# A change to a kernel

A Trainium2 kernel in raw Bass. Each change is traced through the code before it is run; then its result is given, and at the end why.

## The inputs

From the reference program:

~~~python
kernel_name = 'mk_xattn_seq_d2_seqx_r8_058e45'
~~~

The reference program's inputs, by name, type and shape:

~~~text
x: float32 [8, 256, 128]
ctx_1024: float32 [8, 512, 128]
mask_BxS2_bf1: bool [8, 512]
L0_xattn_swq: float32 [128, 128]
L0_xattn_sbq: float32 [128]
L0_xattn_swk: float32 [128, 128]
L0_xattn_sbk: float32 [128]
L0_xattn_swv: float32 [128, 128]
L0_xattn_sbv: float32 [128]
L0_xattn_swo: float32 [128, 128]
L0_xattn_sbo: float32 [128]
L0_xattn_cwq: float32 [128, 128]
L0_xattn_cbq: float32 [128]
L0_xattn_cwk: float32 [128, 128]
L0_xattn_cbk: float32 [128]
L0_xattn_cwv: float32 [128, 128]
L0_xattn_cbv: float32 [128]
L0_xattn_cwo: float32 [128, 128]
L0_xattn_cbo: float32 [128]
L0_xattn_w1: float32 [128, 512]
L0_xattn_b1: float32 [512]
L0_xattn_w2: float32 [512, 128]
L0_xattn_b2: float32 [128]
L0_xattn_g1: float32 [128]
L0_xattn_be1: float32 [128]
L0_xattn_g2: float32 [128]
L0_xattn_be2: float32 [128]
L0_xattn_g3: float32 [128]
L0_xattn_be3: float32 [128]
L1_xattn_Wq: float32 [128, 128]
L1_xattn_Wk: float32 [128, 128]
L1_xattn_Wv: float32 [128, 128]
L1_xattn_Wo: float32 [128, 128]
L1_xattn_g_q: float32 [128]
L1_xattn_g_c: float32 [128]
L1_xattn_g_out: float32 [128]
~~~

## The kernel

This version passes the check below. Parts that the changes do not touch are left out, as marked.

~~~python
from contextlib import ExitStack
import numpy as np
import concourse.bass as bass
from concourse import mybir
ALU = mybir.AluOpType
ACT = mybir.ActivationFunctionType
AX = mybir.AxisListType
F32 = mybir.dt.float32
BF16 = mybir.dt.bfloat16
U8 = mybir.dt.uint8
U32 = mybir.dt.uint32
B, LQ, LK, D, H, FF, WIN = 8, 256, 512, 128, 16, 512, 64
DH = D // H
P = 128
QT = LQ // P
CT_N = LK // P
BLK = WIN
NBLK = LQ // BLK
PAD = BLK
SCALE = float(DH) ** -0.5
NEG = -1.0e30
CAP = 1.0e20
TINY = 1.0e-30
LN_EPS, RMS_EPS = 1e-5, 1e-6
QUADS = H // 4
PAIRS = (3, 2, 1)
NG = sum(PAIRS)
HALF = P // 2
LOCAL = H // 2
ROW_X = DH * NG
ROW_0 = ROW_X + 3
ROW_M = HALF - 3
STACKS = 3
KEYS = (LQ, LK, LK)
TILES = (QUADS, H, H)
MAXT = (QT * QUADS, QT * H, QT * H)
UNITS = 3 * B
class Unit:
    def __init__(self, index):
        self.index = index
        self.stage, self.batch = divmod(index, B)
        self.parity, self.stack = index % 2, index % STACKS
def unit(index):
    return Unit(index) if 0 <= index < UNITS else None
ACT_SMALL = ("XC", "Q", "K", "V", "A", "T", "H")
DVE_SMALL = ("B", "M0", "M1", "D", "O", "F")
FIRST_STEP = "XC Q K"
SECOND_STEP = "XC Q K X X V M0 X X B"
SELF = "S XC B3 S raw Q M1 K X D P0 X A S P1 X M0 O S X V P2"
LAST_SELF = ("X S XC X B3 X S raw Q X M1 D X P0 X K X S A X X P1 X S X M0 X O X X V X P2 X")
CROSS_FFN = ("X S XC X S B3 X S raw Q X S K M1 X H P0a X S D X P0b F X S X S A P1a X S sq0 O X S P1b X S V sq1 X S "
             "M0 P2a X S T sq2 X S P2b X S S P3a S")
CROSS = ("X S XC X S B3 X S raw Q X S K M1 X S P0a X S D X S P0b X S A P1a X S O X S P1b X S V sq0 X S M0 P2a "
         "X S sq1 X S P2b X S T sq2 X S P3a")
LAST_STEP = "B3 raw D A O"
ALL = (0, 1, 2, 3)
SQUARES_OF = {"sq0": (0, 1), "sq1": (2, 3), "sq2": (4, 5)}
class Step:
    def __init__(self, i):
        self.i = i
        self.main, self.nxt, self.n, self.ahead = unit(i), unit(i + 1), unit(i + 2), unit(i + 3)
        self.far = unit(i + 4)
        self.before, self.old = unit(i - 1), unit(i - 2)
        self.ffn, self.ffn_old = (u if u is not None and u.stage == 1 else None for u in (unit(i - 2), unit(i - 3)))
        self.items = [item for item in self.all_items() if item[1] is not None]
    def order(self):
        if self.i < 0:
            return FIRST_STEP if self.i == -2 else SECOND_STEP
        if self.main is None:
            return LAST_STEP
        if self.main.stage == 0:
            return SELF if self.nxt.stage == 0 else LAST_SELF
        return CROSS_FFN if self.ffn_old is not None else CROSS
    def unit_of(self, name):
        if name in ("XC", "Q", "K"):
            return self.n
        if name in ("V", "M0"):
            return self.nxt
        if name == "M1":
            return self.main
        if name in ("D", "A", "O"):
            return self.before
        if name == "B":
            return unit(0)
        return self.ffn if name == "T" else self.ffn_old
    def all_items(self):
        tile = pair = 0
        for name in self.order().split():
# ... lines 89 to 104 left out
            else:
                yield "act" if name in ACT_SMALL else "dve", self.unit_of(name), name
STEPS = [Step(i) for i in range(-2, UNITS + 1)]
def ring_places():
    act, dve = {}, {}
    for s in STEPS:
        for kind, u, what in s.items:
            if kind == "scores":
                act["S", u.index, what] = len(act)
            elif kind == "maxima":
                dve["X", u.index, 2 * what] = len(dve)
                dve["X", u.index, 2 * what + 1] = len(dve)
            elif kind == "act":
                act[what, u.index] = len(act)
            elif kind == "dve":
                dve[what, u.index] = len(dve)
    return act, dve
ACT_AT, DVE_AT = ring_places()
ACT_RING, DVE_RING = 2, 3
def values_before(u, quad=0, chunk=0):
    done = sum(4 if i < B else 8 for i in range(u.index))
    return done + (quad if u.stage == 0 else 2 * quad + chunk // 2)
def values_after(u):
    return values_before(u) + (4 if u.stage == 0 else 8)
STACK_LOADS = 16 * 4
def mask_loads(u):
    return 32 * ((u.index - u.stack) // STACKS - (2 * B + (u.stack - 2 * B) % STACKS - u.stack) // STACKS + 1)
def two_layer_kernel(nc, a, out):
    with ExitStack() as ctx:
        def sb(name, shape, dt=F32):
            return ctx.enter_context(nc.sbuf_tensor(name, shape, dt))
        def sem(name):
            return ctx.enter_context(nc.semaphore(name))
        aps = ctx.enter_context(nc.psum_tensor("aps", [P, ACT_RING, 1024], F32))
        dps = ctx.enter_context(nc.psum_tensor("dps", [P, DVE_RING, 512], F32))
        pv = ctx.enter_context(nc.psum_tensor("pv", [P, 512], F32))
# ... lines 141 to 162 left out
        nsq, nsum, nms, nrs = sb("nsq", [P, D]), sb("nsum", [P, 6]), sb("nms", [P, 6]), sb("nrs", [P, 6])
        minushalf, spare = sb("minushalf", [P, 8]), sb("spare", [P, 8])
        x2, x2b = sb("x2", [P, QT, D]), [sb(f"x2b{i}", [P, QT, D]) for i in range(2)]
        x2T = sb("x2T", [P, LQ])
        hT = sb("hT", [P, FF // P, LQ])
        class Norm:
            def __init__(self, name):
                self.y, self.z, self.zg = (sb(name + end, [P, QT, D]) for end in ("_y", "_z", "_zg"))
                self.bst, self.bag = sb(name + "_bst", [P, QT, 6]), sb(name + "_bag", [P, QT, 2])
                self.sq, self.ysum = sb(name + "_sq", [P, D]), sb(name + "_ysum", [P, QT])
                self.ms, self.rs = sb(name + "_ms", [P, QT]), sb(name + "_rs", [P, QT])
                self.summed, self.stats = sem(name + "_summed"), sem(name + "_stats")
                self.root, self.normed, self.scaled = sem(name + "_root"), sem(name + "_normed"), sem(name + "_scaled")
        attn_norm, ffn_norm = Norm("attn"), Norm("ffn")
        ident = sb("ident", [P, P])
        identb = sb("identb", [P, P], BF16)
# ... lines 179 to 193 left out
        b2b = rows[:, 2, :]
        gam = [rows[:, 3 + i, :] for i in range(4)]
        bet = [rows[:, 7 + i, :] for i in range(3)]
        kmu = sb("kmu", [B, LK], U8)
        kmask = sb("kmask", [B, LK], BF16)
        qd = nc.dram_tensor("q_parts", [P, NG, LQ], BF16).ap()
        kd = nc.dram_tensor("k_parts", [P, NG, LK], BF16).ap()
        kmd = nc.dram_tensor("key_mask_rows", [B, LK], BF16).ap()
        qd_rows = qd.rearrange("(h d) g q -> (d g) h q", d=DH)
        kd_rows = kd.rearrange("(h d) g q -> (d g) h q", d=DH)
        x_first, win_loaded, first_loaded = sem("x_first"), sem("win_loaded"), sem("first_loaded")
        masks_loaded, ffn_loaded = sem("masks_loaded"), sem("ffn_loaded")
        consts_loaded, x_loaded = sem("consts_loaded"), sem("x_loaded")
        stack_zeroed = [sem(f"stack_zeroed{i}") for i in range(STACKS)]
        stack_rows = [sem(f"stack_rows{i}") for i in range(STACKS)]
        mask_rows = [sem(f"mask_rows{i}") for i in range(STACKS)]
        zeros_loaded = [sem(f"zeros_loaded{i}") for i in range(STACKS)]
        mask_loaded, mask_made, mask_stored = sem("mask_loaded"), sem("mask_made"), sem("mask_stored")
        zero_set, pads_set, values_set, power_set = sem("zero_set"), sem("pads_set"), sem("values_set"), sem("power_set")
        split_set = sem("split_set")
        qk_weights, v_weights, bias_cols, bias_made = (sem("qk_weights"), sem("v_weights"), sem("bias_cols"),
                                                       sem("bias_made"))
        ctx_loaded = [sem("ctx_loaded0"), sem("ctx_loaded1")]
        squares_summed, means_made, inputs_normed = sem("squares_summed"), sem("means_made"), sem("inputs_normed")
        act_filled, act_emptied = sem("act_filled"), sem("act_emptied")
        dve_filled, dve_emptied = sem("dve_filled"), sem("dve_emptied")
        q_steps, k_steps = sem("q_steps"), sem("k_steps")
        q_stored, k_stored = sem("q_stored"), sem("k_stored")
        stacks_loaded = sem("stacks_loaded")
        m_steps = [sem("m_steps0"), sem("m_steps1")]
        mrows_loaded = [sem("mrows_loaded0"), sem("mrows_loaded1")]
        pv_done, raw_copied = sem("pv_done"), sem("raw_copied")
        den_steps = sem("den_steps")
        xb_ready, x_ready, x2_steps = sem("xb_ready"), sem("x_ready"), sem("x2_steps")
        out_stored = sem("out_stored")
        waits_passed = sem("waits_passed")
        SQUARES = QT + CT_N
        def alone(eng):
            eng.sem_inc(waits_passed, 1)
        def rows_in(g, first, last):
            return slice(HALF * g + first, HALF * g + last)
        def halves(t):
            return t.rearrange("p t (g l) -> p t g l", g=2)
        def by_halves(weights):
            return weights.rearrange("p (a b e) -> p b a e", b=2, e=2 * DH)
        def as_halves(weights):
            return weights.rearrange("p (b a e) -> p b a e", b=2, a=QUADS)
        def ctx_loads(u):
            return 16 * ((u.index - B) // 2 + 1)
        def in_cross(u):
            return u.index - B
        def in_last(u):
            return u.index - 2 * B
        def load_rows(eng):
            for g in range(2):
                eng.dma_start(kst[0][rows_in(g, ROW_M, HALF), :, :], a["c_ones"][:, 0:LOCAL, :]
                              ).then_inc(stack_rows[0], 16)
                eng.dma_start(qst[0][rows_in(g, ROW_X, ROW_0), :, :], a["c_ones"][:, 0:LOCAL, 0:LQ]
                              ).then_inc(stack_rows[0], 16)
                slopes = a["c_slopes"].rearrange("r (a b c) k -> r a b c k", b=2, c=2)
                for c in range(2):
                    eng.dma_start(kst[0][rows_in(g, ROW_X, ROW_0), :, PAD:PAD + LQ].rearrange(
# ... lines 256 to 261 left out
        def copy_rows(eng, i):
            for g in range(2):
                eng.dma_start(kst[i][rows_in(g, ROW_X, HALF), :, :], kst[0][rows_in(g, ROW_X, HALF), :, :]
                              ).then_inc(stack_rows[i], 16)
                eng.dma_start(qst[i][rows_in(g, ROW_X, ROW_0), :, :], qst[0][rows_in(g, ROW_X, ROW_0), :, :]
                              ).then_inc(stack_rows[i], 16)
        block = ctx.enter_context(nc.Block())
        def const_loads():
            yield wo[:, :, :], a["w_out"]
            yield rows[:, :, :], a["vectors"].rearrange("(o v) d -> o v d", o=1).to_broadcast([P, 10, D])
            yield pick[:, :], a["c_pick"]
        FIRST = 16 * 3
        CONSTS = 16 * len(list(const_loads()))
        STACK_ROWS = (16 * 10, 16 * 4, 16 * 4)
        @block.sync
        def _(sp):
# ... lines 278 to 287 left out
            def load_context(u):
                if u.index >= B + 2:
                    if u.stage == 1 or u.index - 2 < 2 * B:
                        sp.wait_ge(act_filled, ACT_AT["XC", u.index - 2] + 1)
                    else:
                        sp.wait_ge(inputs_normed, in_last(u) - 1)
                sp.dma_start(cin[u.parity][:, :, :], a["ctx_1024"][u.batch].rearrange("(t p) d -> p t d", p=P)
                             ).then_inc(ctx_loaded[u.parity], 16)
            def store_q(n):
                if n.index > 0:
                    sp.wait_ge(stacks_loaded, STACK_LOADS * n.index)
                sp.wait_ge(q_steps, 3 * n.index + 3)
                at = 0
                for count in PAIRS:
                    sp.dma_start(qd[:, at:at + count, :], qs[:, 0:count, :]).then_inc(q_stored, 16)
                    at += count
            def store_k(n):
                nk = KEYS[n.stage]
                sp.wait_ge(k_steps, 3 * n.index + 3)
                at = 0
                for part, count in enumerate(PAIRS):
                    sp.dma_start(kd[:, at:at + count, 0:nk], ks[:, part:part + 1, 0:nk].to_broadcast([P, count, nk])
                                 ).then_inc(k_stored, 16)
                    at += count
            def load_mask(n):
                if n.index >= STACKS:
                    old = unit(n.index - STACKS)
                    sp.wait_ge(act_filled, ACT_AT["S", old.index, TILES[old.stage] - 1] + 1)
                for g in range(2):
                    extra = kst[n.stack][rows_in(g, ROW_X, ROW_0), :, :]
                    if n.stage == 1 and n.batch < STACKS:
                        sp.dma_start(extra, a["c_zeros"]).then_inc(zeros_loaded[n.stack], 16)
                    elif n.stage == 2:
                        src = kmd[n.batch].rearrange("(o p k) -> o p k", o=1, p=1)
                        sp.dma_start(extra[0:1, :, :], src.to_broadcast([1, LOCAL, LK])
                                     ).then_inc(mask_rows[n.stack], 16)
            def load_stacks(n):
                nk = KEYS[n.stage]
                col = PAD if n.stage == 0 else 0
                k, q = kst[n.stack], qst[n.stack]
                if n.index < STACKS:
                    sp.wait_ge(stack_rows[n.stack], STACK_ROWS[n.stack])
                sp.wait_ge(q_stored, 48 * n.index + 48)
                for g in range(2):
                    sp.dma_start(q[rows_in(g, 0, ROW_X), :, :], qd_rows[:, LOCAL * g:LOCAL * g + LOCAL, :]
                                 ).then_inc(stacks_loaded, 16)
                sp.wait_ge(k_stored, 48 * n.index + 48)
                for g in range(2):
                    sp.dma_start(k[rows_in(g, 0, ROW_X), :, col:col + nk],
                                 kd_rows[:, LOCAL * g:LOCAL * g + LOCAL, 0:nk]).then_inc(stacks_loaded, 16)
            def store_out(u):
                sp.wait_ge(attn_norm.scaled, u.index + 1)
                sp.dma_start(out[u.batch].rearrange("(t p) d -> p t d", p=P), attn_norm.zg[:, :, :]
                             ).then_inc(out_stored, 16)
            def load_maxima(u, half):
                mine = slice(LOCAL // 2 * half, LOCAL // 2 * half + LOCAL // 2)
                sp.wait_ge(dve_emptied, DVE_AT[f"M{half}", u.index] + 1)
                for g in range(2):
                    sp.dma_start(qst[u.stack][rows_in(g, ROW_M, HALF), mine, :], mT[half][12 * g:12 * g + 12, :]
                                 ).then_inc(mrows_loaded[half], 16)
            for s in STEPS:
# ... lines 349 to 354 left out
                if s.i == 0:
                    sp.dma_start(w1[:, :], a["L0_xattn_w1"]).then_inc(ffn_loaded, 16)
                    sp.dma_start(w2[:, :, :], a["L0_xattn_w2"].rearrange("(f p) d -> p f d", p=P)
                                 ).then_inc(ffn_loaded, 16)
                    sp.dma_start(kmu[:, :], a["mask_BxS2_bf1"]).then_inc(mask_loaded, 16)
                if s.i == 2:
                    sp.wait_ge(mask_made, 1)
                    sp.dma_start(kmd, kmask[:, :]).then_inc(mask_stored, 16)
                if s.main is not None:
                    load_maxima(s.main, 1)
                if s.far is not None and s.far.stage > 0:
                    load_context(s.far)
                if s.n is not None:
                    if s.n.index == 2 * B:
                        sp.wait_ge(mask_stored, 16)
                    load_mask(s.n)
                    store_q(s.n)
                    store_k(s.n)
                early = s.i == -2 or s.i >= B
                if s.n is not None and early:
                    load_stacks(s.n)
                if s.nxt is not None:
                    load_maxima(s.nxt, 0)
                if s.n is not None and not early:
                    load_stacks(s.n)
                if s.old is not None and s.old.stage == 2:
                    store_out(s.old)
            store_out(unit(UNITS - 1))
            sp.wait_ge(out_stored, 16 * B)
        @block.tensor
        def _(pe):
            pe.wait_ge(x_first, 32)
            def act_entry(*key):
                at = ACT_AT[key]
                if at >= ACT_RING:
                    pe.wait_ge(act_emptied, at - ACT_RING + 1)
                return aps[:, at % ACT_RING, :]
            def dve_entry(*key):
                at = DVE_AT[key]
                if at >= DVE_RING:
                    pe.wait_ge(dve_emptied, at - DVE_RING + 1)
                return dps[:, at % DVE_RING, :]
            def one_hot(g):
                return identb[rows_in(g, 0, HALF), HALF * g:HALF * g + BLK]
            def scores(u, t):
                if t % (TILES[u.stage] // 2) == 0:
                    pe.wait_ge(mrows_loaded[t // (TILES[u.stage] // 2)], 32 * u.index + 32)
                dst = act_entry("S", u.index, t)
                k, q = kst[u.stack], qst[u.stack]
                if u.stage == 0:
                    for g in range(2):
                        nc.tensor.matmul(dst[:, 512 * g:512 * g + 512].rearrange("p (c q) -> p c q", q=BLK),
                                         band[rows_in(g, 0, HALF), :],
                                         one_hot(g).rearrange("p (o q) -> p o q", o=1).to_broadcast([BLK, 8, BLK]),
                                         start=True, stop=False, skip_group_check=True)
                    for j in range(2):
                        for c in range(NBLK):
# ... lines 412 to 427 left out
            def max_scores(u, n):
                if n == 0:
# ... lines 430 to 434 left out
                    if u.index == 0:
                        pe.wait_ge(masks_loaded, 32)
                    if u.stage == 1 and u.batch < STACKS:
                        pe.wait_ge(zeros_loaded[u.stack], 32)
                tile, four = n // 2 % QT, n // 4
# ... lines 440 to 484 left out
            def act_small(name, u):
# ... lines 486 to 488 left out
                if name == "XC":
# ... lines 490 to 496 left out
                    for t in range(QT):
                        src = xn[:, t, :] if s == 2 else xs[:, u.batch, t, :]
                        mm = nc.tensor.transpose(dst[:, t * P:(t + 1) * P], src, ident[:, :])
                    if s > 0:
# ... lines 501 to 503 left out
                elif name == "Q":
                    pe.wait_ge(act_emptied, ACT_AT["XC", u.index] + 1)
                    if u.batch == 0:
                        pe.wait_ge(qk_weights, 2 * s + 1)
                    mm = nc.tensor.matmul(dst[:, 0:LQ], w[f"q{s}"], x[:, PAD:], start=True, stop=True)
                elif name == "K":
                    pe.wait_ge(act_emptied, ACT_AT["XC", u.index] + 1)
                    if u.batch == 0:
                        pe.wait_ge(qk_weights, 2 * s + 2)
                    mm = nc.tensor.matmul(dst[:, 0:KEYS[s]], w[f"k{s}"], x[:, PAD:] if s == 0 else ct,
                                          start=True, stop=True)
                elif name == "V":
                    if u.index == 0:
                        pe.wait_ge(win_loaded, 16)
                        pe.wait_ge(pads_set, 2)
                    if u.batch == 0 and s == 2:
                        pe.wait_ge(v_weights, 1)
                    pe.wait_ge(act_emptied, ACT_AT["XC", u.index] + 1)
# ... lines 522 to 532 left out
                elif name == "H":
                    pe.wait_ge(act_emptied, ACT_AT["T", u.index] + 1)
                    if u.batch == 0:
                        pe.wait_ge(ffn_loaded, 32)
                    for f in range(FF // P):
# ... lines 538 to 574 left out
            for s in STEPS:
                for kind, u, what in s.items:
# ... lines 577 to 580 left out
                    elif kind == "values":
                        weighted_values(u, *what)
                    elif kind == "act":
                        act_small(what, u)
                    elif kind == "dve":
                        dve_small(what, u)
        @block.scalar
        def _(act):
            act.dma_start(identb[:, :], a["c_identb"]).then_inc(masks_loaded, 16)
            act.dma_start(band[:, :], a["c_mask_q"][:, 1, :]).then_inc(masks_loaded, 16)
            act.wait_ge(power_set, 1)
            nc.scalar.copy(spare[:, :], minushalf[:, :])
            for dst, src in const_loads():
                act.dma_start(dst, src).then_inc(consts_loaded, 16)
            def entry(*key):
                act.wait_ge(act_filled, ACT_AT[key] + 1)
                return aps[:, ACT_AT[key] % ACT_RING, :]
            def exponentials(u, t):
                src = entry("S", u.index, t)
                quad, part = (t, 0) if u.stage == 0 else (t // 4, t % 4)
                if part % 2 == 0 and u.index > 0:
                    old = unit(u.index - 1)
                    act.wait_ge(pv_done, values_before(old, quad, 0 if old.stage == 0 else 2 if u.stage == 0 else part) + 1)
                nc.scalar.activation(probs[:, quad, part * 1024:(part + 1) * 1024], src, ACT.Exp, scale=SCALE
                                     ).then_inc(act_emptied, 1)
            def take(name, u):
                s = u.stage
                src = entry(name, u.index)
                if name == "XC":
                    n = LQ if s == 0 else LQ + LK
                    nc.scalar.copy(xc[u.parity][:, PAD:PAD + n], src[:, 0:n]).then_inc(act_emptied, 1)
                elif name in ("Q", "K"):
                    n = LQ if name == "Q" else KEYS[s]
                    dst, parts, steps, stored = (qf, qs, q_steps, q_stored) if name == "Q" else (kf, ks, k_steps, k_stored)
                    if u.index == 0:
                        act.wait_ge(first_loaded, FIRST)
                    if u.index > 0:
                        act.wait_ge(steps, 3 * u.index)
                        act.wait_ge(stored, 48 * u.index)
                    for to in (dst[:, 0:n], parts[:, 0, 0:n]):
                        if s == 2:
                            ins = nc.scalar.copy(to, src[:, 0:n])
                        else:
                            col = 2 * s + (name == "K")
                            ins = nc.scalar.activation(to, src[:, 0:n], ACT.Identity, bias=qk_cols[:, col:col + 1])
                    ins.then_inc(act_emptied, 1)
                elif name == "V":
                    if u.index < 2:
                        act.wait_ge(values_set, 2)
                    else:
                        act.wait_ge(pv_done, values_after(unit(u.index - 2)))
                    for gg in range(2):
                        first = 4 * gg
                        ins = nc.scalar.copy(
                            vp[u.parity][:, :, :, :].rearrange("p c (r h) e -> p (c r) h e", r=2)
                            [:, :, first:first + 4, 16 * gg:16 * gg + DH],
                            src[:, 0:512].rearrange("p (c r h d) -> p (c r) h d", c=4, r=2, d=DH)
                            [:, :, first:first + 4, :])
                    ins.then_inc(act_emptied, 1)
                elif name == "A":
                    if u.index > 0:
                        act.wait_ge(dve_filled, DVE_AT["O", u.index - 1] + 1)
                    nc.scalar.copy(attT[:, :], src[:, 0:LQ]).then_inc(act_emptied, 1)
                elif name == "T":
                    nc.scalar.copy(x2T[:, :], src[:, 0:LQ]).then_inc(act_emptied, 1)
                elif name == "H":
                    if u.batch > 0:
                        act.wait_ge(dve_filled, DVE_AT["F", u.index - 1] + 1)
                    for f in range(FF // P):
                        ins = nc.scalar.activation(hT[:, f, :], src[:, f * LQ:(f + 1) * LQ], ACT.Gelu,
                                                   bias=cols[:, 6 + f:7 + f])
                    ins.then_inc(act_emptied, 1)
            def copy_raw(u):
                act.wait_ge(pv_done, values_after(u))
                if u.index > 0:
                    act.wait_ge(dve_filled, DVE_AT["D", u.index - 1] + 1)
                nc.scalar.copy(raw[:, :], pv[:, :]).then_inc(raw_copied, 1)
            def square_inputs(u, which):
                if which[0] == 0:
                    act.wait_ge(x_ready, u.index - B + 1)
                    act.wait_ge(ctx_loaded[u.parity], ctx_loads(u))
                    if u.batch > 0:
                        act.wait_ge(means_made, 2 * in_last(u))
                for k in which:
                    src = xs[:, u.batch, k, :] if k < QT else cin[u.parity][:, k - QT, :]
                    if in_last(u) * SQUARES + k > 0:
                        act.wait_ge(squares_summed, in_last(u) * SQUARES + k)
                    nc.scalar.activation(nsq[:, :], src, ACT.Square, accum_out=nsum[:, k:k + 1]
                                         ).then_inc(squares_summed, 1)
            for s in STEPS:
                for kind, u, what in s.items:
                    if kind == "scores":
                        exponentials(u, what)
                    elif kind == "act":
                        take(what, u)
                    elif kind == "raw":
                        copy_raw(u)
                    elif kind == "squares":
                        square_inputs(u, what)
        @block.vector
        def _(dve):
            nc.vector.memset(minushalf[:, :], -0.5).then_inc(power_set, 1)
            nc.vector.memset(zero[:, :], 0.0).then_inc(zero_set, 1)
            nc.vector.memset(kst[2][:, :, :].bitcast(U32), 0).then_inc(stack_zeroed[2], 1)
            nc.vector.memset(qst[2][:, :, :].bitcast(U32), 0).then_inc(stack_zeroed[2], 1)
            dve.wait_ge(win_loaded, 16)
            for s in range(3):
                if s == 2:
                    dve.wait_ge(first_loaded, FIRST)
                for i, n in enumerate("qk"):
                    dst, src = as_halves(w[n + str(s)]), by_halves(win[:, 3 * s + i, :])
                    if s == 2:
                        ins = nc.vector.tensor_scalar(dst, src, cols[:, 4 + i:5 + i], None, ALU.mult)
                    else:
                        ins = nc.vector.tensor_copy(dst, src)
                    ins.then_inc(qk_weights, 1)
            nc.vector.tensor_scalar(w["v2"], win[:, 8, :], cols[:, 5:6], None, ALU.mult).then_inc(v_weights, 1)
            for i in range(2):
                nc.vector.memset(xc[i][:, 0:PAD], 0.0).then_inc(pads_set, 1)
            dve.wait_ge(zero_set, 1)
            for s in range(2):
                nc.vector.tensor_scalar(bvb[:, s, :], zero[:, :], cols[:, 10 + s:11 + s], None, ALU.add
                                        ).then_inc(bias_cols, 1)
            for i in range(2):
                nc.vector.memset(vp[i][:, :, :, :], 0.0).then_inc(zero_set, 1)
            for i in range(2):
                dve.wait_ge(zero_set, 2 + i)
                for gg in range(2):
                    for r in range(2):
                        heads = slice(4 * (2 * r + gg), 4 * (2 * r + gg) + 4)
                        ins = nc.vector.memset(vp[i][:, :, heads, 16 * gg + DH:16 * gg + 2 * DH], 1.0)
                ins.then_inc(values_set, 1)
            def make_key_mask():
                dve.wait_ge(mask_loaded, 16)
                nc.vector.tensor_scalar(kmask[:, :], kmu[:, :], -NEG, NEG, ALU.mult, ALU.add).then_inc(mask_made, 1)
            def entry(*key):
                dve.wait_ge(dve_filled, DVE_AT[key] + 1)
                return dps[:, DVE_AT[key] % DVE_RING, :]
            def maximum(u, n):
                src = entry("X", u.index, n)
                half = n // (MAXT[u.stage] // 2)
                if n % (MAXT[u.stage] // 2) == 0 and u.index > 0:
                    dve.wait_ge(m_steps[half], 5 * u.index)
                g, tile = n % 2, n // 2 % QT
                if u.stage == 0:
                    at = 8 * half + 4 * g
                    ins = nc.vector.tensor_reduce(negmax[:, tile, at:at + 4], src.rearrange("p (h k) -> p h k", h=4),
                                                  AX.X, ALU.max, negate=True)
                else:
                    at = 8 * half + 4 * g + n // 4 % 4
                    ins = nc.vector.tensor_reduce(negmax[:, tile, at:at + 1], src, AX.X, ALU.max, negate=True)
                ins.then_inc(dve_emptied, 1)
            def take(name, u):
                s = u.stage
                src = entry(name, u.index)
                if name == "B":
                    dve.wait_ge(consts_loaded, CONSTS)
                    nc.vector.tensor_tensor(bo2[0][:, :], src[:, 0:D], bob[0], ALU.add).then_inc(bias_made, 1)
                    nc.vector.tensor_tensor(bo2[1][:, :], src[:, D:2 * D], bob[1], ALU.add).then_inc(dve_emptied, 1)
                elif name == "D":
                    both = src[:, 0:4 * 72].rearrange("p (g c) -> p g c", g=4)
                    nc.vector.tensor_scalar(den[:, :, :], both[:, :, 64:72], TINY, None, ALU.max).then_inc(den_steps, 1)
                    dve.wait_ge(den_steps, 2 * u.index + 1)
                    nc.vector.reciprocal(rden[:, :, :], den[:, :, :]).then_inc(den_steps, 1)
                    dve.wait_ge(den_steps, 2 * u.index + 2)
                    if u.index > 0:
                        dve.wait_ge(act_filled, ACT_AT["A", u.index - 1] + 1)
                    nc.vector.tensor_tensor(
                        att[:, :, :].rearrange("p t (r h d) -> p (t r) h d", r=2, d=DH),
                        both[:, :, 0:64].rearrange("p g (h d) -> p g h d", d=DH),
                        rden[:, :, :].rearrange("p g (h o) -> p g h o", o=1).to_broadcast([P, 4, 8, DH]),
                        ALU.mult).then_inc(dve_emptied, 1)
                elif name in ("M0", "M1"):
                    half = int(name[1])
                    if u.index > 0:
                        dve.wait_ge(mrows_loaded[half], 32 * u.index)
                    nc.vector.tensor_copy(mT[half][:, :], src.bitcast(BF16)[0:3 * H // 2, 0:LQ]).then_inc(dve_emptied, 1)
                elif name in ("O", "F"):
                    chain, other = (attn_norm, xb) if name == "O" else (ffn_norm, x2b[u.parity])
                    count = u.index if name == "O" else in_cross(u)
                    if name == "O":
                        dve.wait_ge(xb_ready, u.index + 1)
                    else:
                        dve.wait_ge(x2_steps, 2 * in_cross(u) + 2)
                    if count > 0:
                        dve.wait_ge(chain.scaled, count)
                        alone(dve)
                    nc.vector.tensor_tensor(chain.y[:, :, :].rearrange("p t d -> p (t d)"), src[:, 0:QT * D],
                                            other[:, :, :].rearrange("p t d -> p (t d)"), ALU.add
                                            ).then_inc(dve_emptied, 1)
                    dve.wait_ge(dve_emptied, DVE_AT[name, u.index] + 1)
                    for t in range(QT):
                        if s == 2:
                            nc.vector.tensor_tensor_reduce(chain.sq[:, :], chain.y[:, t, :], chain.y[:, t, :], 1.0, 0.0,
                                                           ALU.mult, ALU.add, chain.ysum[:, t:t + 1]
                                                           ).then_inc(chain.stats, 1)
                            if t < QT - 1:
                                dve.wait_ge(chain.stats, QT * count + t + 1)
                        else:
                            nc.vector.bn_stats(chain.bst[:, t, :], chain.y[:, t, :]).then_inc(chain.summed, 1)
                    if s < 2:
                        for t in range(QT):
                            dve.wait_ge(chain.summed, QT * count + t + 1)
                            alone(dve)
                            nc.vector.bn_aggr(chain.bag[:, t, :], chain.bst[:, t, :]).then_inc(chain.stats, 1)
            for s in STEPS:
                if s.i == 1:
                    make_key_mask()
                for kind, u, what in s.items:
                    if kind == "maxima":
                        maximum(u, 2 * what)
                        maximum(u, 2 * what + 1)
                    elif kind == "dve":
                        take(what, u)
        @block.gpsimd
        def _(pool):
            for i in range(2):
                nc.gpsimd.memset(kst[i][:, :, :].bitcast(U32), 0).then_inc(stack_zeroed[i], 1)
                nc.gpsimd.memset(qst[i][:, :, :].bitcast(U32), 0).then_inc(stack_zeroed[i], 1)
            for i in range(2):
                nc.gpsimd.memset(msplit[i][:, :, :], 0.0).then_inc(split_set, 1)
            pool.wait_ge(split_set, 2)
            pool.wait_ge(power_set, 1)
            def rows_of(t):
                return t.rearrange("p (o d) -> p o d", o=1).to_broadcast([P, QT, D])
            def split_maxima(u, half):
                steps, cap, rest = m_steps[half], halves(mcap[half][:, :, :]), halves(mrest[half][:, :, :])
                last = MAXT[u.stage] // 2 * (half + 1) - 1
                pool.wait_ge(dve_emptied, DVE_AT["X", u.index, last] + 1)
                if u.index > 0:
                    pool.wait_ge(dve_filled, DVE_AT[f"M{half}", u.index - 1] + 1)
                alone(pool)
                src = halves(negmax[:, :, H // 2 * half:H // 2 * (half + 1)])
                parts = msplit[half][:, :, 0:3 * H // 2].rearrange("p t (g i l) -> p t g i l", g=2, i=3)
                part = [parts[:, :, :, i, :] for i in range(3)]
                nc.gpsimd.tensor_scalar(cap, src, CAP, None, ALU.min).then_inc(steps, 1)
                nc.gpsimd.tensor_scalar(part[0], src, CAP, None, ALU.min).then_inc(steps, 1)
                pool.wait_ge(steps, 5 * u.index + 2)
                nc.gpsimd.tensor_tensor(rest, cap, part[0], ALU.subtract).then_inc(steps, 1)
                nc.gpsimd.tensor_tensor(part[1], cap, part[0], ALU.subtract).then_inc(steps, 1)
                pool.wait_ge(steps, 5 * u.index + 4)
                nc.gpsimd.tensor_tensor(part[2], rest, part[1], ALU.subtract).then_inc(steps, 1)
            def norm_inputs(u):
                pool.wait_ge(squares_summed, SQUARES * (in_last(u) + 1))
                alone(pool)
                nc.gpsimd.tensor_scalar(nms[:, :], nsum[:, :], 1.0 / D, RMS_EPS, ALU.mult, ALU.add
                                        ).then_inc(means_made, 1)
                pool.wait_ge(means_made, 2 * in_last(u) + 1)
                nc.gpsimd.tensor_tensor(nrs[:, :], nms[:, :], minushalf[:, 0:SQUARES], ALU.pow
                                        ).then_inc(means_made, 1)
                pool.wait_ge(means_made, 2 * in_last(u) + 2)
                pool.wait_ge(act_filled, ACT_AT["XC", u.index - 1] + 1)
                alone(pool)
                r = nrs[:, :].rearrange("p (t o) -> p t o", o=1).to_broadcast([P, SQUARES, D])
                nc.gpsimd.tensor_tensor(xn[:, :, :], xs[:, u.batch, :, :], r[:, 0:QT, :], ALU.mult)
                nc.gpsimd.tensor_tensor(cn[:, :, :], cin[u.parity][:, :, :], r[:, QT:, :], ALU.mult
                                        ).then_inc(inputs_normed, 1)
            def split(u, src, rest, parts, n, name, steps):
                pool.wait_ge(act_emptied, ACT_AT[name, u.index] + 1)
                nc.gpsimd.tensor_tensor(rest[:, 0:n], src[:, 0:n], parts[:, 0, 0:n], ALU.subtract).then_inc(steps, 1)
                nc.gpsimd.tensor_tensor(parts[:, 1, 0:n], src[:, 0:n], parts[:, 0, 0:n], ALU.subtract
                                        ).then_inc(steps, 1)
                pool.wait_ge(steps, 3 * u.index + 2)
                nc.gpsimd.tensor_tensor(parts[:, 2, 0:n], rest[:, 0:n], parts[:, 1, 0:n], ALU.subtract
                                        ).then_inc(steps, 1)
            def residual(u):
# ... lines 847 to 852 left out
                if u.stage > 0:
                    pool.wait_ge(x_ready, u.index - B + 1)
                alone(pool)
                if u.stage < 2:
                    ins = nc.gpsimd.tensor_tensor(xb[:, :, :], xs[:, u.batch, :, :], rows_of(bo2[u.stage][:, :]),
                                                  ALU.add)
                else:
                    ins = nc.gpsimd.tensor_copy(xb[:, :, :], xs[:, u.batch, :, :])
                ins.then_inc(xb_ready, 1)
            def root(chain, u, count):
                pool.wait_ge(chain.stats, QT * count + QT)
                alone(pool)
                if u.stage == 2:
                    nc.gpsimd.tensor_scalar(chain.ms[:, :], chain.ysum[:, :], 1.0 / D, RMS_EPS, ALU.mult, ALU.add
                                            ).then_inc(chain.root, 1)
                else:
                    src = chain.bag[:, :, 1:2].rearrange("p t o -> p (t o)")
                    nc.gpsimd.tensor_scalar(chain.ms[:, :], src, LN_EPS, None, ALU.add).then_inc(chain.root, 1)
                pool.wait_ge(chain.root, 2 * count + 1)
                nc.gpsimd.tensor_tensor(chain.rs[:, :], chain.ms[:, :], minushalf[:, 0:QT], ALU.pow
                                        ).then_inc(chain.root, 1)
                pool.wait_ge(chain.root, 2 * count + 2)
            def layer_norm(chain, u, count, g, dst, ready):
                root(chain, u, count)
                for t in range(QT):
                    nc.gpsimd.tensor_scalar(chain.z[:, t, :], chain.y[:, t, :], chain.bag[:, t, 0:1],
                                            chain.rs[:, t:t + 1], ALU.subtract, ALU.mult).then_inc(chain.normed, 1)
                pool.wait_ge(chain.normed, QT * count + QT)
                nc.gpsimd.tensor_tensor(chain.zg[:, :, :], chain.z[:, :, :], rows_of(gam[g]), ALU.mult
                                        ).then_inc(chain.scaled, 1)
                pool.wait_ge(chain.scaled, count + 1)
                nc.gpsimd.tensor_tensor(dst[:, :, :], chain.zg[:, :, :], rows_of(bet[g]), ALU.add
                                        ).then_inc(ready, 1)
            def finish_attention(u):
                chain = attn_norm
                if u.stage == 2:
                    if u.batch > 0:
                        pool.wait_ge(out_stored, 16 * u.batch)
                    root(chain, u, u.index)
                    for t in range(QT):
                        nc.gpsimd.tensor_scalar(chain.z[:, t, :], chain.y[:, t, :], chain.rs[:, t:t + 1], None,
                                                ALU.mult).then_inc(chain.normed, 1)
                    pool.wait_ge(chain.normed, QT * u.index + QT)
                    nc.gpsimd.tensor_tensor(chain.zg[:, :, :], chain.z[:, :, :], rows_of(gam[3]), ALU.mult
                                            ).then_inc(chain.scaled, 1)
                elif u.stage == 0:
                    layer_norm(chain, u, u.index, 0, xs[:, u.batch, :, :], x_ready)
                else:
                    if u.batch > 0:
                        pool.wait_ge(act_filled, ACT_AT["T", u.index - 1] + 1)
                    if u.batch > 1:
                        pool.wait_ge(dve_emptied, DVE_AT["F", u.index - 2] + 1)
                    layer_norm(chain, u, u.index, 1, x2, x2_steps)
                    pool.wait_ge(x2_steps, 2 * in_cross(u) + 1)
                    nc.gpsimd.tensor_tensor(x2b[u.parity][:, :, :], x2[:, :, :], rows_of(b2b), ALU.add).then_inc(x2_steps, 1)
            for s in STEPS:
                if s.main is not None:
                    split_maxima(s.main, 1)
                if s.before is not None:
                    residual(s.before)
                if s.n is not None:
                    split(s.n, qf, qr, qs, LQ, "Q", q_steps)
                    split(s.n, kf, kr, ks, KEYS[s.n.stage], "K", k_steps)
                late = s.main is not None and s.main.stage == 0
                if s.old is not None and not late:
                    finish_attention(s.old)
                if s.nxt is not None:
                    split_maxima(s.nxt, 0)
                if s.old is not None and late:
                    finish_attention(s.old)
                if s.ahead is not None and s.ahead.stage == 2:
                    norm_inputs(s.ahead)
                if s.ffn_old is not None:
                    layer_norm(ffn_norm, s.ffn_old, in_cross(s.ffn_old), 2, xs[:, s.ffn_old.batch, :, :], x_ready)
            finish_attention(unit(UNITS - 1))
def shape_constants():
    bf = np.dtype("bfloat16")
    c = {}
    c["c_ident"] = np.eye(P, dtype=np.float32)
    c["c_identb"] = np.eye(P, dtype=np.float32).astype(bf)
    j = np.arange(2 * BLK)[:, None]
    i = np.arange(BLK)[None, :]
    band = (j <= i + BLK) & (j > i)
    first = band & (j >= BLK)
    c["c_mask_t"] = np.where(np.concatenate([first] + [band] * (NBLK - 1), 1), 0.0, NEG).astype(bf)
    c["c_mask_q"] = np.where(np.stack([np.concatenate([first.T, band.T]), np.concatenate([band.T, band.T])], 1),
                             0.0, NEG).astype(bf)
    pick = np.zeros((P, 72), np.float32)
    for gg in range(2):
        for j4 in range(4):
            for d in range(DH):
                pick[32 * j4 + 16 * gg + d, DH * (4 * gg + j4) + d] = 1.0
            pick[32 * j4 + 16 * gg + DH, 64 + 4 * gg + j4] = 1.0
    c["c_pick"] = pick
    slope = 2.0 ** (-8.0 * np.arange(1, H + 1) / H)
    place = np.arange(PAD + LQ) - (PAD + LQ) // 2
    rest = (slope[:, None] * place[None, :] / SCALE)
    parts = []
    for _ in range(3):
        parts.append(rest.astype(bf))
        rest = rest - parts[-1].astype(np.float64)
    c["c_slopes"] = np.stack(parts)
    c["c_ones"] = np.ones((3, H, LK), bf)
    c["c_zeros"] = np.zeros((3, H // 2, LK), bf)
    return c
def kernel(**inputs):
# ... lines 959 to 963 left out
    def take(*names):
        return [np.asarray(given.pop(n)) for n in names]
# ... lines 966 to 977 left out
    for name, value in given.items():
        value = np.ascontiguousarray(value)
        arrays[f"in_{name}_dram"] = value
        args[name] = nc.dram_tensor(f"in_{name}_dram", value.shape, _mybir.dt.from_np(value.dtype),
                                    kind="ExternalInput").ap()
    out = nc.dram_tensor("out_0_dram", (B, LQ, D), F32, kind="ExternalOutput").ap()
# ... lines 984 to 987 left out
~~~

## The check

Each version is built for the chip and then run in the instruction-level simulator with its race detector on. The run must end, and the outputs must be finite and agree with the reference within bounds. A version can fail by a data race, a semaphore race, a deadlock, NaN or inf, wrong values, a read of memory that it has not written, or a refusal by the build. The simulator fills memory that was never written with NaN and refuses most reads of bytes that still belong to an earlier tile. The race detector takes semaphore waits and drains, with what follows from them, as order. Queue order serves between TensorE's matmuls and transposes, except in the row-tile case below; on another engine it does not order a compute instruction's write after an earlier compute instruction's read, whatever the distance. It also counts as data races, when nothing orders them, two engines on one PSUM bank and 32-partition quadrant, reads included; two matmuls from different row tiles of one tiling mode into one bank and quadrant; and two Pool instructions in which different Q7 cores both read or both write the same 16 partitions, the cores being counted from each operand's start partition. A wait on an engine's compute instruction covers its earlier compute instructions. Most reads of SBUF or PSUM bytes last written under another tensor's name are refused, padding included.

## Change 1, to the kernel above

~~~diff
--- before.py
+++ after.py
@@ -225,7 +225,8 @@
         pv_done, raw_copied = sem("pv_done"), sem("raw_copied")
         den_steps = sem("den_steps")
         xb_ready, x_ready, x2_steps = sem("xb_ready"), sem("x_ready"), sem("x2_steps")
-        out_stored = sem("out_stored")
+        out_stored, last_stored = sem("out_stored"), sem("last_stored")
+        last_root, last_powered, last_scaled = sem("last_root"), sem("last_powered"), sem("last_scaled")
         waits_passed = sem("waits_passed")
         SQUARES = QT + CT_N
         def alone(eng):
@@ -379,8 +380,11 @@
                     load_stacks(s.n)
                 if s.old is not None and s.old.stage == 2:
                     store_out(s.old)
-            store_out(unit(UNITS - 1))
+            sp.wait_ge(last_scaled, 1)
+            sp.dma_start(out[B - 1].rearrange("(t p) d -> p t d", p=P)[:, 0, :], attn_norm.zg[:, 0, :]
+                         ).then_inc(out_stored, 16)
             sp.wait_ge(out_stored, 16 * B)
+            sp.wait_ge(last_stored, 16)
         @block.tensor
         def _(pe):
             pe.wait_ge(x_first, 32)
@@ -677,6 +681,9 @@
                         copy_raw(u)
                     elif kind == "squares":
                         square_inputs(u, what)
+            act.wait_ge(last_scaled, QT)
+            act.dma_start(out[B - 1].rearrange("(t p) d -> p t d", p=P)[:, 1, :], attn_norm.zg[:, 1, :]
+                          ).then_inc(last_stored, 16)
         @block.vector
         def _(dve):
             nc.vector.memset(minushalf[:, :], -0.5).then_inc(power_set, 1)
@@ -730,6 +737,17 @@
                     at = 8 * half + 4 * g + n // 4 % 4
                     ins = nc.vector.tensor_reduce(negmax[:, tile, at:at + 1], src, AX.X, ALU.max, negate=True)
                 ins.then_inc(dve_emptied, 1)
+            def normalise_last(u):
+                chain = attn_norm
+                dve.wait_ge(chain.stats, QT * u.index + QT)
+                nc.vector.tensor_scalar(chain.ms[:, :], chain.ysum[:, :], 1.0 / D, RMS_EPS, ALU.mult, ALU.add
+                                        ).then_inc(last_root, 1)
+                dve.wait_ge(last_powered, 1)
+                dve.wait_ge(out_stored, 16 * u.batch)
+                alone(dve)
+                for t in range(QT):
+                    nc.vector.scalar_tensor_tensor(chain.zg[:, t, :], chain.y[:, t, :], chain.rs[:, t:t + 1], gam[3],
+                                                   ALU.mult, ALU.mult).then_inc(last_scaled, 1)
             def take(name, u):
                 s = u.stage
                 src = entry(name, u.index)
@@ -778,6 +796,8 @@
                                 dve.wait_ge(chain.stats, QT * count + t + 1)
                         else:
                             nc.vector.bn_stats(chain.bst[:, t, :], chain.y[:, t, :]).then_inc(chain.summed, 1)
+                    if u.index == UNITS - 1:
+                        normalise_last(u)
                     if s < 2:
                         for t in range(QT):
                             dve.wait_ge(chain.summed, QT * count + t + 1)
@@ -924,7 +944,9 @@
                     norm_inputs(s.ahead)
                 if s.ffn_old is not None:
                     layer_norm(ffn_norm, s.ffn_old, in_cross(s.ffn_old), 2, xs[:, s.ffn_old.batch, :, :], x_ready)
-            finish_attention(unit(UNITS - 1))
+            pool.wait_ge(last_root, 1)
+            nc.gpsimd.tensor_tensor(attn_norm.rs[:, :], attn_norm.ms[:, :], minushalf[:, 0:QT], ALU.pow
+                                    ).then_inc(last_powered, 1)
 def shape_constants():
     bf = np.dtype("bfloat16")
     c = {}
~~~

### Trace

1. The diff, hunk by hunk.
 - Semaphores: `last_stored`, `last_root`, `last_powered` and `last_scaled` are added.
 - SP tail: `store_out(unit(UNITS - 1))` becomes a wait on `last_scaled` ≥ 1 and a DMA of `zg[:, 0, :]` counted on `out_stored`; a wait on `last_stored` ≥ 16 is added.
 - ACT tail: a wait on `last_scaled` ≥ 2 and a DMA of `zg[:, 1, :]` counted on `last_stored`.
 - DVE: `normalise_last` reads `ysum`, `y`, `rs` and `gam[3]`, and writes `ms` and `zg`. It is called in `take` after the per-`t` loop when `u.index == 23`.
 - Pool tail: `finish_attention(unit(23))` becomes one `pow` from `ms` to `rs`.

2. Which call reaches `normalise_last`? UNITS = 24, so unit 23 has stage 2, batch 7. The branch serves names "O" and "F". "F" belongs to `ffn_old`, which must have stage 1, so only "O" can match. "O" of unit 23 is the last item of `LAST_STEP` at s.i = 24, where `before` = unit 23. It runs once, with `chain` = `attn_norm` and count = 23. The `if s < 2` part is skipped.

3. The square sums. The loop issues `tensor_tensor_reduce` for t = 0, waits for `stats` ≥ 47, then issues t = 1, which takes `stats` to 48. `dve.wait_ge(chain.stats, QT * u.index + QT)` asks for 2·23+2 = 48. The Trainium skill warns that a same-engine read of a fresh `[P,1]` statistic is stale without a semaphore; here that wait stands before `ysum` is read. All 24 units add two increments to `stats`, the earlier stages through `bn_aggr`, so the value is exact.

4. Does the DVE write of `ms` overtake a Pool access of unit 22? Pool's `root` for unit 22 wrote `ms`, and its `pow` read it. Before writing `y` for unit 23, DVE ran `dve.wait_ge(chain.scaled, count)` with 23. The 23rd increment sits on Pool's `zg` multiply of unit 22, later than both accesses. A wait on an engine's compute instruction covers its earlier compute instructions, so the write is ordered.

5. Pool's `pow`. It reads `ms` after `pool.wait_ge(last_root, 1)`, which is attached to the DVE write. `minushalf` was covered by `pool.wait_ge(power_set, 1)` at the start. It writes `rs`, and queue order gives nothing for a write after a read on Pool. The last readers of `rs` are unit 22's two `z` instructions, with `normed` reaching 46. Pool passed `pool.wait_ge(chain.normed, QT * u.index + QT)`, which is 2·22+2 = 46, in `finish_attention(22)`. The earlier `pow` was waited for with `chain.root` ≥ 46. Operands are [P, 2] fp32 in SBUF from partition 0, the same form that `root` uses, so each core keeps to its own partitions.

6. DVE reads `rs` after `dve.wait_ge(last_powered, 1)`, which is on the `pow` itself. `y` was written by DVE and waited for through `dve_emptied`, with the reduces behind that. `gam[3]` is `rows[:, 6, :]`, filled by `const_loads` on the ACT queue. Has DVE itself any order after that load? `take("B")` executes `dve.wait_ge(consts_loaded, CONSTS)`, with CONSTS = 48 for three DMAs, in the second step. That closes it. The declaration of `rows` is left out; its printed uses show a three-dimensional tensor of ten D-wide rows.

7. Who still holds `zg` when DVE writes it? Pool wrote it for unit 22, covered by `scaled` ≥ 23. Pool's reads in the `bet` adds of stages 0 and 1 are older still and covered with it. The remaining reader is the DMA of `store_out(22)`. `out_stored` grows by 16 for each of units 16 to 22, seven stores, so 112; `dve.wait_ge(out_stored, 16 * u.batch)` asks for 16·7 = 112, the full total of all seven. The two new writes go to different `t` slices and neither reads `zg`.

8. Could another increment satisfy that 112? The eighth DMA also increments `out_stored`, but SP issues it only after `last_scaled` ≥ 1, which DVE raises after its own wait on 112. Partial completions of the eighth cannot stand in for the seventh. Among the earlier seven, store b is issued after Pool's `scaled` for that unit, and Pool had waited for 16·b, so at most one is in flight.

9. Legality and arithmetic of `scalar_tensor_tensor`: the inputs are [P, 128] tensors in SBUF and a [P, 1] fp32 scalar, all starting at partition 0, so no quadrant differs. It forms (y · rs) · gamma, the product that Pool formed through `z`. The mean is `ysum`/D + RMS_EPS and the power is −0.5, as before. fp32 SBUF output has no restriction here.

10. The stores. SP's wait on 1 covers the t = 0 write; the Vector queue is strict FIFO, so the first increment of `last_scaled` is t = 0's. While that DMA reads `zg[:, 0, :]`, DVE may write `zg[:, 1, :]`: different bytes. ACT waits for `last_scaled` ≥ QT = 2 before reading slice 1. After the rearrange both sides are [128, 128], and the output rows are 0..127 and 128..255 of `out[7]`, disjoint. SP and ACT both may issue plain DMAs. A separate semaphore for ACT's DMA keeps completions apart.

11. Can the tail stall? Pool at step 24 runs `residual(23)`, giving `xb_ready` 24, then `finish_attention(22)`, needing `out_stored` ≥ 96 and giving `scaled` 23. SP then stores unit 22 and reaches 112. DVE gives `last_root`, Pool gives `last_powered`, DVE gives `last_scaled` 1 and 2, and both DMAs go. SP's final waits are 16·8 = 128, met by 7+1 stores, and `last_stored` 16, met by one. ACT's new wait stands after all its items, so PE and DVE never need ACT afterwards.

12. What did the removed Pool call feed? `scaled` = 24 was wanted only by the removed `store_out(23)`. `normed` and `root` of unit 23 were waited for only inside that call. No surviving printed wait asks for them.

13. Space: no buffer is added. Four semaphores join about 67 printed ones, below the 256 on the core, of which some are reserved. `waits_passed` gets one more increment from DVE, and no printed line waits on it.

14. Parts of `residual`, `all_items` and `dve_small` are left out; the diff touches none of them, and what they hold before unit 23's "O" is unchanged. No fault was found. The riskiest new access is DVE's overwrite of `zg` while unit 22's store may be reading it, closed by `dve.wait_ge(out_stored, 16 * u.batch)`; next is `rs`, closed by the wait on `last_powered`. The forecast is that the version passes.

Verdict before the run: it passes the check (chance of passing: 93 in 100).

### Result

The version passed the check. It also gave the right result on a Trainium2 chip.

## Why change 1 passed

A near version deadlocked:

~~~text
DeadlockException: Deadlock detected!
simulate(): machine quiescent with 5 timeline(s) still parked — deadlock:
  Core 0: DVE is stuck at I-10656 (EventSemaphore, just before kernel.py:749): last_powered (Sem168) is 0 and must be >= 1. Nothing found on this core adds to it.
  Core 0: ACT is stuck at I-8702 (DMACopy, kernel.py:685): last_scaled (Sem169) is 0 and must be >= 2. DVE I-10657 (TensorScalarPtr, kernel.py:749) would add 1, but comes 1 instruction after I-10656, where DVE is stuck; 1 more instruction would add to it.
[cut]
~~~

From that version to this one:

~~~diff
--- before.py
+++ after.py
@@ -945,4 +945,7 @@
                 if s.ffn_old is not None:
                     layer_norm(ffn_norm, s.ffn_old, in_cross(s.ffn_old), 2, xs[:, s.ffn_old.batch, :, :], x_ready)
+            pool.wait_ge(last_root, 1)
+            nc.gpsimd.tensor_tensor(attn_norm.rs[:, :], attn_norm.ms[:, :], minushalf[:, 0:QT], ALU.pow
+                                    ).then_inc(last_powered, 1)
 def shape_constants():
     bf = np.dtype("bfloat16")
~~~

The new tail is a chain across engines. DVE writes `ms` and adds to `last_root`. Pool computes `rs` and adds to `last_powered`. DVE then writes `zg` and adds to `last_scaled` twice, and SP and ACT each store one slice.

It could most easily break at `dve.wait_ge(last_powered, 1)`. The only line that meets this wait is Pool's `pow` with `.then_inc(last_powered, 1)`, issued after `pool.wait_ge(last_root, 1)`. No wait runs backwards: DVE attaches `last_root` before it parks.

The near version lacks exactly these Pool lines. Its message has DVE stuck with `last_powered` at 0 and "Nothing found on this core adds to it". ACT is stuck at `last_scaled` ≥ 2, because both increments come after DVE's wait. SP's wait for `last_scaled` ≥ 1 is likely parked too, but the message is cut before any line on it.

The deciding rule, that a wait needs an increment that can be reached, comes from the code and the message. The same `pow` supplies the fresh `rs`; dropping both it and the wait on it is not run.

The overwrite of `zg` is kept by `dve.wait_ge(out_stored, 16 * u.batch)`: 16·7 = 112, the full total of the stores of units 16 to 22. The chip run also gave the right result.

The trace in hindsight. The forecast was right. Step 11 decided it: it follows `last_root`, `last_powered` and `last_scaled` in turn and names Pool as the giver of the link that the near version lacks; step 5 places the wait and the `pow`. The recount agrees: `stats` 48, `root` and `normed` 46, `out_stored` 112 and then 128, and 67 printed semaphores before the four new ones. Step 14 ranks the `zg` overwrite first, and its closing line holds. Step 6 leans on the left-out declaration of `rows`, and step 14 on the left-out parts of `residual`, `all_items` and `dve_small`; the pass settles these doubts for the check, and the chip's right result agrees.

To carry over. When a kernel's last computation is split across engines with new one-shot semaphores, find for each new wait the instruction that increments it, and check that its engine reaches it without needing the waiter's later work. Then check that each reused buffer's last reader, a DMA included, is waited for at its full count.
